# A change to a kernel

A Trainium2 kernel in Tile. Each change is traced through the code before it is run; then its result is given, and at the end why.

## The inputs

The reference program's inputs, by name, type and shape:

~~~text
x: float32 [8, 256, 512]
ctx_2048: float32 [8, 256, 512]
mask_BxSxS2_ff0: float32 [8, 256, 256]
g_xattn: float32 [1]
g_ffn: float32 [1]
L0_xattn_wq: float32 [512, 512]
L0_xattn_bq: float32 [512]
L0_xattn_wk: float32 [512, 512]
L0_xattn_bk: float32 [512]
L0_xattn_wv: float32 [512, 512]
L0_xattn_bv: float32 [512]
L0_xattn_wo: float32 [512, 512]
L0_xattn_bo: float32 [512]
L0_ffn_w_gate: float32 [1408, 512]
L0_ffn_w_up: float32 [1408, 512]
L0_ffn_w_down: float32 [512, 1408]
L0_ffn_up_reorder_index: int32 [512]
L0_ffn_down_reorder_index: int32 [1408]
~~~

## The kernel

This version passes the check below.

~~~python
from contextlib import ExitStack
from functools import partial
import concourse.bass as bass
import concourse.tile as tile
from concourse import mybir
from concourse.masks import make_identity
from concourse._compat import with_exitstack
F32 = mybir.dt.float32
BF16 = mybir.dt.bfloat16
FP8 = mybir.dt.float8e4
I32 = mybir.dt.int32
U32 = mybir.dt.uint32
AF = mybir.ActivationFunctionType
ALU = mybir.AluOpType
AX = mybir.AxisListType
PSUM = bass.MemoryType.PSUM
DRAM = bass.MemoryType.DRAM
P = 128
MAGIC = 12582912.0
LN_EPS = 1e-5
Q_EPS = 1e-8
R127 = 1.0 / 127.0
R448 = 1.0 / 448.0
F8_MAX = 240.0
UNIT = 1.0 / (F8_MAX / 2) ** 2
@with_exitstack
def tile_flamingo_block(
    ctx: ExitStack,
    tc: tile.TileContext,
    x: bass.AP,
    cond: bass.AP,
    mask: bass.AP,
    g_xattn: bass.AP,
    g_ffn: bass.AP,
    wq: bass.AP,
    bq: bass.AP,
    wk: bass.AP,
    bk: bass.AP,
    wv: bass.AP,
    bv: bass.AP,
    wo: bass.AP,
    bo: bass.AP,
    w_gate: bass.AP,
    w_up: bass.AP,
    w_down: bass.AP,
    up_idx: bass.AP,
    down_idx: bass.AP,
    out: bass.AP,
):
    nc = tc.nc
    B, S, C = x.shape
    L = cond.shape[1]
    I = w_gate.shape[0]
    H = 16
    D = C // H
    KC = C // P
    IC = I // P
    TPB = S // P
    LC = L // P
    NT = B * TPB
    HPC = P // D
    ISD = float(1.0 / (D ** 0.5))
    ICH = [(s, min(512, I - s)) for s in range(0, I, 512)]
    xf = x.rearrange("b s c -> (b s) c")
    of = out.rearrange("b s c -> (b s) c")
    const = ctx.enter_context(tc.tile_pool(name="const", bufs=1))
    dram = ctx.enter_context(tc.tile_pool(name="dram", bufs=1, space=DRAM))
    def ctile(shape, name, dt=F32):
        return const.tile(shape, dt, tag=name, name=name)
    x_sb = ctile([P, NT, C], "x_sb")
    def load_x(b):
        nc.sync.dma_start(
            x_sb[:, b * TPB : (b + 1) * TPB, :], x[b].rearrange("(t p) c -> p t c", p=P)
        )
    bq_c = ctile([P, KC], "bq_c")
    nc.scalar.dma_start(bq_c, bq.rearrange("(k p) -> p k", p=P))
    bk_c = ctile([P, KC], "bk_c")
    nc.scalar.dma_start(bk_c, bk.rearrange("(k p) -> p k", p=P))
    bv_b = ctile([P, C], "bv_b")
    nc.scalar.dma_start(bv_b, bv.partition_broadcast(P))
    bo_b = ctile([P, C], "bo_b")
    nc.scalar.dma_start(bo_b, bo.partition_broadcast(P))
    gate = ctile([P, 2], "gate")
    nc.scalar.dma_start(gate[:, 0:1], g_xattn.partition_broadcast(P))
    nc.scalar.dma_start(gate[:, 1:2], g_ffn.partition_broadcast(P))
    d_i = ctile([P, IC], "d_i", I32)
    nc.scalar.dma_start(d_i, down_idx.rearrange("(k p) -> p k", p=P))
    u_i = ctile([P, KC], "u_i", I32)
    nc.scalar.dma_start(u_i, up_idx.rearrange("(k p) -> p k", p=P))
    ident = ctile([P, P], "ident")
    make_identity(nc, ident)
    ident_b = ctile([P, P], "ident_b", BF16)
    nc.vector.tensor_copy(ident_b, ident)
    zeros = ctile([P, IC], "zeros")
    nc.vector.memset(zeros, 0.0)
    ones = ctile([P, 1], "ones")
    nc.vector.memset(ones, 1.0)
    dd_i = ctile([P, IC], "dd_i", I32)
    for k in range(IC):
        nc.gpsimd.indirect_dma_start(
            out=dd_i[:, k : k + 1],
            out_offset=None,
            in_=down_idx.rearrange("(r e) -> r e", e=1),
            in_offset=bass.IndirectOffsetOnAxis(ap=d_i[:, k : k + 1].bitcast(U32), axis=0),
        )
    wT = {n: ctile([P, KC, I], f"{n}T", BF16) for n in ("gate", "up")}
    wdT = ctile([P, IC, C], "wdT", BF16)
    s_w = {n: ctile([P, IC], f"s_{n}") for n in ("gate", "up")}
    s_d = ctile([P, KC], "s_d")
    mu_b = ctile([P, C], "mu_b")
    md_b = ctile([P, I], "md_b", BF16)
    mx2 = ctile([P, NT], "mx2")
    var2 = ctile([P, NT], "var2")
    scr_w = {
        n: dram.tile([C, I], BF16, tag=f"scr_{n}", name=f"scr_{n}") for n in ("gate", "up")
    }
    scr_d = dram.tile([I, C], BF16, tag="scr_d", name="scr_d")
    held_u = dram.tile([C, 1], F32, tag="held_u", name="held_u")
    held_d = dram.tile([I, 1], F32, tag="held_d", name="held_d")
    scr_x = [dram.tile([C, S], BF16, tag=f"scr_x{b}", name=f"scr_x{b}") for b in range(B)]
    def fp8_grid(rp, src, rs, dst, n, name):
        v = rp.tile([P, n], F32, tag="r_v", name=f"v_{name}")
        nc.scalar.activation(v, src, AF.Identity, scale=rs)
        a = rp.tile([P, n], FP8, tag="r_a", name=f"a_{name}")
        nc.scalar.activation(a, v, AF.Abs, scale=0.5, saturate=False)
        q = rp.tile([P, n], FP8, tag="r_q", name=f"q_{name}")
        nc.vector.tensor_scalar(q, v, F8_MAX, -F8_MAX, ALU.min, ALU.max, saturate=False)
        nc.vector.scalar_tensor_tensor(dst, a, F8_MAX / 2, q, ALU.max, ALU.mult)
    def scale_of(pool, mx, s, name):
        nc.vector.tensor_scalar(s, mx, R448, None, ALU.mult)
        rs = pool.tile([P, s.shape[-1]], F32, tag="rs", name=f"rs_{name}")
        nc.vector.reciprocal(rs, s)
        return rs
    def int8_scale(pool, mx, s, name):
        nc.vector.tensor_scalar(s, mx, R127, Q_EPS, ALU.mult, ALU.max)
        rs = pool.tile([P, s.shape[-1]], F32, tag="rs8", name=f"rs8_{name}")
        nc.vector.reciprocal(rs, s)
        return rs
    def absmax(dst, src):
        nc.vector.tensor_reduce(dst, src, AX.X, ALU.max, apply_absolute_value=True)
    with ExitStack() as actx:
        wp = actx.enter_context(tc.tile_pool(name="wp", bufs=1))
        ld = actx.enter_context(tc.tile_pool(name="ld", bufs=2))
        kv = actx.enter_context(tc.tile_pool(name="kv", bufs=2))
        at = actx.enter_context(tc.tile_pool(name="at", bufs=2))
        rp = actx.enter_context(tc.tile_pool(name="rp", bufs=2))
        one = actx.enter_context(tc.tile_pool(name="one", bufs=1))
        sm = actx.enter_context(tc.tile_pool(name="sm", bufs=4))
        ps_s = actx.enter_context(tc.tile_pool(name="ps_s", bufs=1, space=PSUM))
        ps_t = actx.enter_context(tc.tile_pool(name="ps_t", bufs=2, space=PSUM))
        ps_o = actx.enter_context(tc.tile_pool(name="ps_o", bufs=1, space=PSUM))
        ps_m = actx.enter_context(tc.tile_pool(name="ps_m", bufs=3, space=PSUM))
        def bank(name, dt=F32):
            n = 512 if dt == F32 else 1024
            return ps_m.tile([P, n], dt, tag="m", name=name)
        mv1 = wp.tile([P, NT, 2], F32, tag="mv1", name="mv1")
        rstd1, nmean1, sx, rsx, qa, qb = (
            wp.tile([P, NT], F32, tag=n, name=n)
            for n in ("rstd1", "nmean1", "sx", "rsx", "qa", "qb")
        )
        def norm_stats(t):
            st = sm.tile([P, 6], F32, tag="st", name=f"st1_{t}")
            nc.vector.bn_stats(st, x_sb[:, t, :])
            nc.vector.bn_aggr(mv1[:, t, :], st)
        def norm_rstd(t0, t1):
            ts = slice(t0, t1)
            nc.vector.tensor_scalar(rstd1[:, ts], mv1[:, ts, 1], LN_EPS, None, ALU.add)
            nc.scalar.activation(rstd1[:, ts], rstd1[:, ts], AF.Sqrt)
            nc.vector.reciprocal(rstd1[:, ts], rstd1[:, ts])
            nc.vector.tensor_scalar(nmean1[:, ts], mv1[:, ts, 0], -1.0, None, ALU.mult)
        def norm_max(t):
            xc = rp.tile([P, C], F32, tag="r_v", name=f"xc_{t}")
            nc.scalar.activation(xc, x_sb[:, t, :], AF.Identity, bias=nmean1[:, t : t + 1])
            absmax(sx[:, t : t + 1], xc)
        def norm_scales(t0, t1):
            ts = slice(t0, t1)
            nc.vector.tensor_tensor(sx[:, ts], sx[:, ts], rstd1[:, ts], ALU.mult)
            nc.vector.tensor_scalar(sx[:, ts], sx[:, ts], R127, Q_EPS, ALU.mult, ALU.max)
            nc.vector.reciprocal(rsx[:, ts], sx[:, ts])
            nc.vector.tensor_tensor(qa[:, ts], rsx[:, ts], rstd1[:, ts], ALU.mult)
            nc.vector.tensor_tensor(qb[:, ts], qa[:, ts], nmean1[:, ts], ALU.mult)
        def norm_steps(t0, t1):
            steps = [partial(norm_stats, t) for t in range(t0, t1)]
            steps += [partial(norm_rstd, t0, t1)]
            steps += [partial(norm_max, t) for t in range(t0, t1)]
            return steps + [partial(norm_scales, t0, t1)]
        wT8 = {}
        s8 = {}
        for n, w in (("q", wq), ("o", wo)):
            wT8[n] = wp.tile([P, KC, C], BF16, tag=f"w{n}T", name=f"w{n}T")
            s8[n] = wp.tile([P, KC], F32, tag=f"s_{n}", name=f"s_{n}")
        wTf = {n: wp.tile([P, KC, C], F32, tag=f"w{n}T", name=f"w{n}T") for n in ("k", "v")}
        def load_fp32(n, w, tag):
            halves = []
            for i in range(2):
                wr = kv.tile([P, 2, C], F32, tag=tag, name=f"wr_{n}{i}")
                nc.sync.dma_start(
                    wr, w[i * 2 * P : (i + 1) * 2 * P, :].rearrange("(k p) c -> p k c", p=P)
                )
                halves.append(wr)
            return halves
        def prep_fp32(n, halves):
            for k in range(KC):
                wr = halves[k // 2][:, k % 2, :]
                pt = bank(f"pt_{n}{k}")
                for cc in range(KC):
                    nc.tensor.transpose(
                        pt[:, cc * P : (cc + 1) * P], wr[:, cc * P : (cc + 1) * P], ident
                    )
                nc.scalar.copy(
                    wTf[n][:, :, k * P : (k + 1) * P], pt.rearrange("p (c o) -> p c o", o=P)
                )
        def round_int8(src, rs, dst, name):
            w = rp.tile([P, C], F32, tag="r_w", name=f"ri_{name}")
            nc.vector.tensor_scalar(w, src, rs, MAGIC, ALU.mult, ALU.add)
            nc.vector.tensor_scalar(dst, w, -MAGIC, None, ALU.add)
        def transpose_bf16(src, dst, n, name):
            pt = bank(f"tb_{name}", BF16)
            for k in range(n):
                nc.tensor.transpose(
                    pt[:, k * P : (k + 1) * P], src[:, k * P : (k + 1) * P], ident_b
                )
            nc.any.tensor_copy(dst, pt[:, : n * P].rearrange("p (k o) -> p k o", o=P))
        def prep_int8(n, w):
            for k in range(KC):
                wr = ld.tile([P, C], F32, tag="wr", name=f"wr_{n}{k}", bufs=2)
                nc.sync.dma_start(wr, w[k * P : (k + 1) * P, :])
                sk = s8[n][:, k : k + 1]
                absmax(sk, wr)
                rs = int8_scale(sm, sk, sk, f"w{n}{k}")
                qw = at.tile([P, C], BF16, tag="q8", name=f"qw_{n}{k}")
                round_int8(wr, rs, qw, f"w{n}{k}")
                transpose_bf16(qw, wT8[n][:, :, k * P : (k + 1) * P], KC, f"w{n}{k}")
        def row_bcast(dst, cols, name):
            n = cols.shape[-1]
            for k0 in range(0, n, 4):
                m = min(4, n - k0)
                pb = bank(f"rb_{name}{k0}")
                for k in range(m):
                    nc.tensor.matmul(
                        pb[:, k * P : (k + 1) * P],
                        cols[:, k0 + k : k0 + k + 1].to_broadcast([P, P]),
                        ident,
                        start=True,
                        stop=True,
                    )
                nc.vector.tensor_copy(dst[:, k0 * P : (k0 + m) * P], pb[:, : m * P])
        def mark_held(table, idx, n_idx):
            ins = nc.gpsimd.dma_start(
                table.rearrange("(k p) e -> p (k e)", p=P), zeros[:, :n_idx]
            )
            tc.keep_in_program_order(ins)
            for k in range(n_idx):
                nc.gpsimd.indirect_dma_start(
                    out=table[:, :],
                    out_offset=bass.IndirectOffsetOnAxis(
                        ap=idx[:, k : k + 1].bitcast(U32), axis=0
                    ),
                    in_=ones,
                    in_offset=None,
                )
        def load_held():
            nc.sync.dma_start(mu_b, held_u.rearrange("c e -> (c e)").partition_broadcast(P))
            md_f = one.tile([P, I], F32, tag="wd", name="md_f")
            nc.sync.dma_start(md_f, held_d.rearrange("c e -> (c e)").partition_broadcast(P))
            nc.vector.tensor_copy(md_b, md_f)
        def prep_up(n, w, k):
            wr = ld.tile([P, C], F32, tag="wr", name=f"wr_{n}{k}", bufs=2)
            nc.gpsimd.indirect_dma_start(
                out=wr,
                out_offset=None,
                in_=w,
                in_offset=bass.IndirectOffsetOnAxis(ap=dd_i[:, k : k + 1].bitcast(U32), axis=0),
            )
            nc.gpsimd.tensor_tensor(wr, wr, mu_b, ALU.mult)
            mx = sm.tile([P, 1], F32, tag="mx", name=f"mx_{n}{k}")
            absmax(mx, wr)
            rs = scale_of(sm, mx, s_w[n][:, k : k + 1], f"{n}{k}")
            qw = at.tile([P, C], BF16, tag="q8", name=f"q_{n}{k}")
            fp8_grid(rp, wr, rs, qw, C, f"{n}{k}")
            transpose_bf16(qw, wT[n][:, :, k * P : (k + 1) * P], KC, f"{n}{k}")
        def gather_up(n):
            nc.sync.dma_start(scr_w[n].rearrange("(k p) i -> p k i", p=P), wT[n])
            for k in range(KC):
                nc.gpsimd.indirect_dma_start(
                    out=wT[n][:, k, :],
                    out_offset=None,
                    in_=scr_w[n][:, :],
                    in_offset=bass.IndirectOffsetOnAxis(ap=u_i[:, k : k + 1].bitcast(U32), axis=0),
                )
        def prep_down(k):
            wr = one.tile([P, I], F32, tag="wd", name=f"wd_{k}")
            nc.sync.dma_start(wr, w_down[k * P : (k + 1) * P, :])
            nc.vector.tensor_tensor(wr, wr, md_b, ALU.mult)
            mx = sm.tile([P, 1], F32, tag="mx", name=f"mx_d{k}")
            absmax(mx, wr)
            rs = scale_of(sm, mx, s_d[:, k : k + 1], f"d{k}")
            for s0, n in ICH:
                qw = at.tile([P, 512], BF16, tag="q8", name=f"q_d{k}_{s0}")
                fp8_grid(rp, wr[:, s0 : s0 + n], rs, qw[:, :n], n, f"d{k}_{s0}")
                transpose_bf16(
                    qw,
                    wdT[:, s0 // P : (s0 + n) // P, k * P : (k + 1) * P],
                    n // P,
                    f"d{k}_{s0}",
                )
        def gather_down():
            nc.sync.dma_start(scr_d.rearrange("(k p) o -> p k o", p=P), wdT)
            for k in range(IC):
                nc.gpsimd.indirect_dma_start(
                    out=wdT[:, k, :],
                    out_offset=None,
                    in_=scr_d[:, :],
                    in_offset=bass.IndirectOffsetOnAxis(ap=d_i[:, k : k + 1].bitcast(U32), axis=0),
                )
        def load_batch(b):
            cr = ld.tile([P, LC, C], F32, tag="cr", name=f"cr_{b}", bufs=1)
            nc.sync.dma_start(cr, cond[b].rearrange("(t p) c -> p t c", p=P))
            mk = ld.tile([P, TPB, L], F32, tag="mk", name=f"mk_{b}")
            nc.sync.dma_start(mk, mask[b].rearrange("(t p) l -> p t l", p=P))
            return cr, mk
        def project_kv(b, cr):
            cT = ld.tile([P, KC, L], F32, tag="cT", name=f"cT_{b}", bufs=1)
            kT = kv.tile([P, KC, L], F32, tag="kT", name=f"kT_{b}")
            v = kv.tile([P, LC, C], F32, tag="v", name=f"v_{b}")
            def transposed(lt):
                pt = bank(f"ct_{b}_{lt}")
                for cc in range(KC):
                    nc.tensor.transpose(
                        pt[:, cc * P : (cc + 1) * P], cr[:, lt, cc * P : (cc + 1) * P], ident
                    )
                nc.scalar.copy(
                    cT[:, :, lt * P : (lt + 1) * P], pt.rearrange("p (c o) -> p c o", o=P)
                )
            def keys(oc):
                pk = bank(f"pk_{b}_{oc}")
                for cc in range(KC):
                    nc.tensor.matmul(
                        pk[:, :L],
                        wTf["k"][:, cc, oc * P : (oc + 1) * P],
                        cT[:, cc, :],
                        start=(cc == 0),
                        stop=(cc == KC - 1),
                    )
                nc.scalar.activation(
                    kT[:, oc, :], pk[:, :L], AF.Identity, bias=bk_c[:, oc : oc + 1]
                )
            def values(lt):
                pv = bank(f"pv_{b}_{lt}")
                for cc in range(KC):
                    nc.tensor.matmul(
                        pv,
                        cT[:, cc, lt * P : (lt + 1) * P],
                        wTf["v"][:, cc, :],
                        start=(cc == 0),
                        stop=(cc == KC - 1),
                    )
                nc.vector.tensor_tensor(v[:, lt, :], pv, bv_b, ALU.add)
            steps = [partial(transposed, lt) for lt in range(LC)]
            steps += [partial(keys, oc) for oc in range(KC)]
            steps += [partial(values, lt) for lt in range(LC)]
            return kT, v, steps
        def project_q(b):
            qT = kv.tile([P, KC, S], F32, tag="qT", name=f"qT_{b}")
            qxT = at.tile([P, KC, S], BF16, tag="qxT", name=f"qxT_{b}")
            sxb = one.tile([P, S], F32, tag="sxb", name=f"sxb_{b}")
            def rows():
                pt = bank(f"qt_{b}", BF16)
                for nt in range(TPB):
                    t = b * TPB + nt
                    xc = rp.tile([P, C], F32, tag="r_v", name=f"xq_{t}")
                    nc.scalar.activation(
                        xc,
                        x_sb[:, t, :],
                        AF.Identity,
                        bias=qb[:, t : t + 1],
                        scale=qa[:, t : t + 1],
                    )
                    qx = at.tile([P, C], BF16, tag="q8", name=f"qx_{t}")
                    nc.vector.tensor_scalar(qx, xc, MAGIC, -MAGIC, ALU.add, ALU.add)
                    for cc in range(KC):
                        nc.tensor.transpose(
                            pt[:, cc * S + nt * P : cc * S + (nt + 1) * P],
                            qx[:, cc * P : (cc + 1) * P],
                            ident_b,
                        )
                nc.any.tensor_copy(qxT, pt.rearrange("p (c n) -> p c n", n=S))
                row_bcast(sxb, sx[:, b * TPB : (b + 1) * TPB], f"sx{b}")
            def queries(oc):
                pq = bank(f"pq_{b}_{oc}")
                for cc in range(KC):
                    nc.tensor.matmul(
                        pq[:, :S],
                        wT8["q"][:, cc, oc * P : (oc + 1) * P],
                        qxT[:, cc, :],
                        start=(cc == 0),
                        stop=(cc == KC - 1),
                    )
                nc.vector.scalar_tensor_tensor(
                    qT[:, oc, :], pq[:, :S], s8["q"][:, oc : oc + 1], sxb, ALU.mult, ALU.mult
                )
                nc.gpsimd.tensor_scalar(
                    qT[:, oc, :], qT[:, oc, :], bq_c[:, oc : oc + 1], ISD, ALU.add, ALU.mult
                )
            return qT, [rows] + [partial(queries, oc) for oc in range(KC)]
        def attention(b, qT, kT, v, mk, others):
            o = kv.tile([P, TPB, C], F32, tag="o", name=f"o_{b}")
            sums = sm.tile([P, TPB, H], F32, tag="sums", name=f"sums_{b}", bufs=2)
            rsum = sm.tile([P, TPB, H], F32, tag="rsum", name=f"rsum_{b}", bufs=2)
            probs, probsT, poT = {}, {}, {}
            NP = H // 2
            PPC = HPC // 2
            def in_turn(first, ins):
                if not first:
                    tc.keep_in_program_order(ins)
            def scores(i):
                heads = (2 * i, 2 * i + 1)
                both = ps_s.tile([P, 2, TPB, L], F32, tag="s", name=f"s_{b}_{i}")
                pss = {h: both[:, h % 2] for h in heads}
                for nt in range(TPB):
                    for h in heads:
                        oc, r0 = h // HPC, (h % HPC) * D
                        ins = nc.tensor.matmul(
                            pss[h][:, nt, :],
                            qT[r0 : r0 + D, oc, nt * P : (nt + 1) * P],
                            kT[r0 : r0 + D, oc, :],
                            start=True,
                            stop=True,
                        )
                        in_turn(nt == 0 and h == heads[0], ins)
                for h in heads:
                    sn = at.tile([P, TPB, L], F32, tag="sn", name=f"sn_{b}_{h}")
                    pr = at.tile([P, TPB, L], F32, tag="pr", name=f"pr_{b}_{h}", bufs=4)
                    nm = sm.tile([P, TPB], F32, tag="nm", name=f"nm_{b}_{h}")
                    for nt in range(TPB):
                        nc.vector.tensor_tensor_reduce(
                            out=sn[:, nt, :],
                            in0=pss[h][:, nt, :],
                            in1=mk[:, nt, :],
                            scale=-1.0,
                            scalar=3.0e38,
                            op0=ALU.add,
                            op1=ALU.min,
                            accum_out=nm[:, nt : nt + 1],
                        )
                        nc.scalar.activation(
                            pr[:, nt, :],
                            sn[:, nt, :],
                            AF.Exp,
                            bias=nm[:, nt : nt + 1],
                            scale=-1.0,
                            accum_out=sums[:, nt, h : h + 1],
                        )
                    probs[h] = pr
            def transposed(i):
                for h in (2 * i, 2 * i + 1):
                    pr = probs.pop(h)
                    pst = ps_t.tile([P, LC, S], F32, tag="t", name=f"t_{b}_{h}")
                    for nt in range(TPB):
                        for lc in range(LC):
                            nc.tensor.transpose(
                                pst[:, lc, nt * P : (nt + 1) * P],
                                pr[:, nt, lc * P : (lc + 1) * P],
                                ident,
                            )
                    pT = at.tile([P, LC, S], F32, tag="pT", name=f"pT_{b}_{h}", bufs=4)
                    if h % 2:
                        nc.scalar.copy(pT, pst)
                    else:
                        nc.vector.tensor_copy(pT, pst)
                    probsT[h] = pT
            def weighted(i):
                heads = (2 * i + 1, 2 * i)
                oc = i // PPC
                if i % PPC == 0:
                    poT[oc] = ps_o.tile([P, S], F32, tag="o", name=f"poT_{b}_{oc}")
                for lc in range(LC):
                    for h in heads:
                        r0 = (h % HPC) * D
                        ins = nc.tensor.matmul(
                            poT[oc][r0 : r0 + D, :],
                            v[:, lc, h * D : (h + 1) * D],
                            probsT[h][:, lc, :],
                            start=(lc == 0),
                            stop=(lc == LC - 1),
                        )
                        in_turn(lc == 0 and h == heads[0], ins)
                for h in heads:
                    del probsT[h]
            def normalised(oc):
                oT = at.tile([P, S], F32, tag="oT", name=f"oT_{b}_{oc}")
                nc.scalar.copy(oT, poT.pop(oc))
                po = bank(f"po_{b}_{oc}")
                for nt in range(TPB):
                    nc.tensor.transpose(
                        po[:, nt * P : (nt + 1) * P], oT[:, nt * P : (nt + 1) * P], ident
                    )
                hs = slice(oc * HPC, (oc + 1) * HPC)
                nc.vector.reciprocal(rsum[:, :, hs], sums[:, :, hs])
                for nt in range(TPB):
                    nc.vector.tensor_tensor(
                        o[:, nt, oc * P : (oc + 1) * P].rearrange("p (h d) -> p h d", d=D),
                        po[:, nt * P : (nt + 1) * P].rearrange("p (h d) -> p h d", d=D),
                        rsum[:, nt, hs].unsqueeze(2).to_broadcast([P, HPC, D]),
                        ALU.mult,
                    )
            last = NP + 2
            given = 0
            for i in range(last + 1):
                if i < NP:
                    scores(i)
                if 0 <= i - 1 < NP:
                    transposed(i - 1)
                if 0 <= i - 2 < NP:
                    weighted(i - 2)
                    if (i - 2) % PPC == PPC - 1:
                        normalised((i - 2) // PPC)
                upto = len(others) * (i + 1) // (last + 1)
                for f in others[given:upto]:
                    f()
                given = upto
            return o
        def project_out(b, o):
            so = sm.tile([P, TPB], F32, tag="so", name=f"so_{b}")
            qoT = at.tile([P, KC, S], BF16, tag="qxT", name=f"qoT_{b}")
            def rows():
                mx = sm.tile([P, TPB], F32, tag="mxo", name=f"mxo_{b}")
                absmax(mx, o)
                rs = int8_scale(sm, mx, so, f"o{b}")
                pt = bank(f"ot_{b}", BF16)
                for nt in range(TPB):
                    qo = at.tile([P, C], BF16, tag="q8", name=f"qo_{b}_{nt}")
                    round_int8(o[:, nt, :], rs[:, nt : nt + 1], qo, f"o{b}_{nt}")
                    for cc in range(KC):
                        nc.tensor.transpose(
                            pt[:, cc * S + nt * P : cc * S + (nt + 1) * P],
                            qo[:, cc * P : (cc + 1) * P],
                            ident_b,
                        )
                nc.any.tensor_copy(qoT, pt.rearrange("p (c n) -> p c n", n=S))
            def product(nt):
                t = b * TPB + nt
                py = bank(f"py_{t}")
                for cc in range(KC):
                    nc.tensor.matmul(
                        py,
                        qoT[:, cc, nt * P : (nt + 1) * P],
                        wT8["o"][:, cc, :],
                        start=(cc == 0),
                        stop=(cc == KC - 1),
                    )
                y = rp.tile([P, C], F32, tag="r_v", name=f"y_{t}")
                nc.vector.scalar_tensor_tensor(
                    y, py, so[:, nt : nt + 1], so_b, ALU.mult, ALU.mult
                )
                nc.gpsimd.tensor_tensor(x_sb[:, t, :], x_sb[:, t, :], bo_b, ALU.add)
                nc.gpsimd.tensor_tensor(x_sb[:, t, :], x_sb[:, t, :], y, ALU.add)
            return [rows] + [partial(product, nt) for nt in range(TPB)]
        def quantise_x2(b):
            xT = at.tile([P, KC, S], BF16, tag="x2T", name=f"x2T_{b}")
            def rows(nt):
                t = b * TPB + nt
                st = sm.tile([P, 6], F32, tag="st", name=f"st2_{t}")
                nc.vector.bn_stats(st, x_sb[:, t, :])
                mv = sm.tile([P, 2], F32, tag="mv", name=f"mv2_{t}")
                nc.vector.bn_aggr(mv, st)
                nc.vector.tensor_copy(var2[:, t : t + 1], mv[:, 1:2])
                xm = one.tile([P, C], F32, tag="xm", name=f"xm_{t}")
                nc.vector.scalar_tensor_tensor(
                    xm, x_sb[:, t, :], mv[:, 0:1], mu_b, ALU.subtract, ALU.mult
                )
                mx = sm.tile([P, 1], F32, tag="mx", name=f"mx2_{t}")
                absmax(mx, xm)
                rs = scale_of(sm, mx, mx2[:, t : t + 1], f"x2_{t}")
                q2 = at.tile([P, C], BF16, tag="q8", name=f"q2_{t}")
                fp8_grid(rp, xm, rs, q2, C, f"x2_{t}")
                transpose_bf16(q2, xT[:, :, nt * P : (nt + 1) * P], KC, f"x2_{t}")
            def store():
                nc.sync.dma_start(scr_x[b].rearrange("(k p) n -> p k n", p=P), xT)
            return [partial(rows, nt) for nt in range(TPB)] + [store]
        cr, mk = load_batch(0)
        halves_k = load_fp32("k", wk, "o")
        halves_v = load_fp32("v", wv, "qT")
        load_x(0)
        prep_fp32("k", halves_k)
        prep_fp32("v", halves_v)
        kT, v, steps = project_kv(0, cr)
        for f in steps:
            f()
        for f in norm_steps(0, TPB):
            f()
        prep_int8("q", wq)
        qT, steps = project_q(0)
        for f in steps:
            f()
        for b in range(1, B):
            load_x(b)
        mark_held(held_u, u_i, KC)
        mark_held(held_d, d_i, IC)
        load_held()
        tg = wp.tile([P, 2], F32, tag="tg", name="tg")
        nc.scalar.activation(tg, gate, AF.Tanh)
        nc.vector.tensor_copy(gate, tg)
        def out_scales():
            row_bcast(so_b, s8["o"], "so")
            nc.vector.tensor_scalar(so_b, so_b, gate[:, 0:1], None, ALU.mult)
            nc.vector.tensor_scalar(bo_b, bo_b, gate[:, 0:1], None, ALU.mult)
        so_b = wp.tile([P, C], F32, tag="so_b", name="so_b")
        start = norm_steps(TPB, NT) + [partial(prep_int8, "o", wo), out_scales]
        pieces = [partial(prep_up, "gate", w_gate, k) for k in range(IC)]
        pieces += [partial(gather_up, "gate")]
        pieces += [partial(prep_up, "up", w_up, k) for k in range(IC)]
        pieces += [partial(gather_up, "up")]
        pieces += [partial(prep_down, k) for k in range(KC)] + [gather_down]
        after = start
        for b in range(B):
            n0, n1 = (len(pieces) * i // (B - 1) for i in (b, b + 1))
            others = after + pieces[n0:n1]
            if b + 1 < B:
                cr, mk_next = load_batch(b + 1)
                kT_next, v_next, kv_steps = project_kv(b + 1, cr)
                qT_next, q_steps = project_q(b + 1)
                others = after + kv_steps + q_steps + pieces[n0:n1]
            o = attention(b, qT, kT, v, mk, others)
            after = project_out(b, o) + quantise_x2(b)
            if b + 1 < B:
                qT, kT, v, mk = qT_next, kT_next, v_next, mk_next
        for f in after:
            f()
    with ExitStack() as fctx:
        fp = fctx.enter_context(tc.tile_pool(name="fp", bufs=1))
        fx = fctx.enter_context(tc.tile_pool(name="fx", bufs=3))
        fw = fctx.enter_context(tc.tile_pool(name="fw", bufs=2))
        fs = fctx.enter_context(tc.tile_pool(name="fs", bufs=4))
        ps_g = fctx.enter_context(tc.tile_pool(name="ps_g", bufs=1, space=PSUM))
        ps_q = fctx.enter_context(tc.tile_pool(name="ps_q", bufs=2, space=PSUM))
        ps_y = fctx.enter_context(tc.tile_pool(name="ps_y", bufs=2, space=PSUM))
        def row_bcast_f(dst, cols, name):
            n = cols.shape[-1]
            for k0 in range(0, n, 4):
                m = min(4, n - k0)
                pb = ps_y.tile([P, C], F32, tag="y", name=f"rb_{name}{k0}")
                for k in range(m):
                    nc.tensor.matmul(
                        pb[:, k * P : (k + 1) * P],
                        cols[:, k0 + k : k0 + k + 1].to_broadcast([P, P]),
                        ident,
                        start=True,
                        stop=True,
                    )
                nc.vector.tensor_copy(dst[:, k0 * P : (k0 + m) * P], pb[:, : m * P])
        sw_b = {}
        for n in ("gate", "up"):
            sw_b[n] = fp.tile([P, I], F32, tag=f"sb_{n}", name=f"sb_{n}")
            row_bcast_f(sw_b[n], s_w[n], n)
        sd_b = fp.tile([P, C], F32, tag="sd_b", name="sd_b")
        row_bcast_f(sd_b, s_d, "sd")
        nc.vector.tensor_scalar(sd_b, sd_b, gate[:, 1:2], None, ALU.mult)
        s_x = fp.tile([P, NT], F32, tag="s_x", name="s_x")
        nc.vector.tensor_scalar(s_x, var2, LN_EPS, None, ALU.add)
        nc.scalar.activation(s_x, s_x, AF.Sqrt)
        nc.vector.reciprocal(s_x, s_x)
        nc.vector.scalar_tensor_tensor(s_x, mx2, UNIT, s_x, ALU.mult, ALU.mult)
        HI = I // 2
        QI = HI // 2
        for b in range(B):
            xg = fx.tile([P, KC, S], BF16, tag="xg", name=f"xg_{b}")
            for k in range(KC):
                nc.gpsimd.indirect_dma_start(
                    out=xg[:, k, :],
                    out_offset=None,
                    in_=scr_x[b][:, :],
                    in_offset=bass.IndirectOffsetOnAxis(ap=u_i[:, k : k + 1].bitcast(U32), axis=0),
                )
            for nt in range(TPB):
                t = b * TPB + nt
                tt = fw.tile([P, I], F32, tag="tt", name=f"tt_{t}")
                for half in range(2):
                    ph = {}
                    for n in ("gate", "up"):
                        ph[n] = ps_g.tile([P, 2, 512], F32, tag=n, name=f"p_{n}_{t}_{half}")
                        for j in range(2):
                            c0 = half * HI + j * QI
                            for k in range(KC):
                                nc.tensor.matmul(
                                    ph[n][:, j, :QI],
                                    xg[:, k, nt * P : (nt + 1) * P],
                                    wT[n][:, k, c0 : c0 + QI],
                                    start=(k == 0),
                                    stop=(k == KC - 1),
                                )
                    cols = slice(half * HI, (half + 1) * HI)
                    def two(a):
                        return a.rearrange("p (j q) -> p j q", q=QI)
                    gs = fw.tile([P, HI], F32, tag="gs", name=f"gs_{t}_{half}")
                    nc.vector.scalar_tensor_tensor(
                        two(gs),
                        ph["gate"][:, :, :QI],
                        s_x[:, t : t + 1],
                        two(sw_b["gate"][:, cols]),
                        ALU.mult,
                        ALU.mult,
                    )
                    sl = fw.tile([P, HI], F32, tag="sl", name=f"sl_{t}_{half}")
                    nc.scalar.activation(sl, gs, AF.Silu)
                    nc.gpsimd.tensor_tensor(sl, sl, sw_b["up"][:, cols], ALU.mult)
                    nc.vector.scalar_tensor_tensor(
                        two(tt[:, cols]),
                        ph["up"][:, :, :QI],
                        s_x[:, t : t + 1],
                        two(sl),
                        ALU.mult,
                        ALU.mult,
                    )
                mx = fs.tile([P, 1], F32, tag="mx", name=f"mxt_{t}")
                absmax(mx, tt)
                st = fs.tile([P, 1], F32, tag="st", name=f"st_{t}")
                rs = scale_of(fs, mx, st, f"t_{t}")
                qt = fw.tile([P, I], BF16, tag="qt", name=f"qt_{t}")
                fp8_grid(fw, tt, rs, qt, I, f"t_{t}")
                qT = fw.tile([P, IC, P], BF16, tag="qT", name=f"qtT_{t}")
                for k0 in range(0, IC, 8):
                    m = min(8, IC - k0)
                    pt = ps_q.tile([P, 8, P], BF16, tag="q", name=f"ptq_{t}_{k0}")
                    for k in range(m):
                        nc.tensor.transpose(
                            pt[:, k, :], qt[:, (k0 + k) * P : (k0 + k + 1) * P], ident_b
                        )
                    nc.scalar.copy(qT[:, k0 : k0 + m, :], pt[:, :m, :])
                py = ps_y.tile([P, C], F32, tag="y", name=f"yp_{t}")
                for k in range(IC):
                    nc.tensor.matmul(
                        py, qT[:, k, :], wdT[:, k, :], start=(k == 0), stop=(k == IC - 1)
                    )
                sy = fs.tile([P, 1], F32, tag="sy", name=f"sy_{t}")
                nc.vector.tensor_scalar(sy, st, UNIT, None, ALU.mult)
                yo = fw.tile([P, C], F32, tag="yo", name=f"yo_{t}")
                nc.vector.scalar_tensor_tensor(yo, py, sy, sd_b, ALU.mult, ALU.mult)
                nc.gpsimd.tensor_tensor(yo, yo, x_sb[:, t, :], ALU.add)
                nc.sync.dma_start(of[t * P : (t + 1) * P, :], yo)
_INS = [
    "x",
    "ctx_2048",
    "mask_BxSxS2_ff0",
    "g_xattn",
    "g_ffn",
    "L0_xattn_wq",
    "L0_xattn_bq",
    "L0_xattn_wk",
    "L0_xattn_bk",
    "L0_xattn_wv",
    "L0_xattn_bv",
    "L0_xattn_wo",
    "L0_xattn_bo",
    "L0_ffn_w_gate",
    "L0_ffn_w_up",
    "L0_ffn_w_down",
    "L0_ffn_up_reorder_index",
    "L0_ffn_down_reorder_index",
]
_OUTS = [((8, 256, 512), "float32")]
def kernel(**inputs):
    import numpy as _np
    import concourse.bacc as _bacc
    import concourse.tile as _tile
    from concourse import mybir as _mybir
    from concourse.bass_utils import run_bass_kernel_spmd as _run
    nc = _bacc.Bacc("TRN2", target_bir_lowering=False, num_devices=1)
    arrays, args = {}, []
    for name in _INS:
        a = _np.ascontiguousarray(inputs[name])
        arrays[f"in_{name}_dram"] = a
        args.append(
            nc.dram_tensor(
                f"in_{name}_dram", a.shape, _mybir.dt.from_np(a.dtype), kind="ExternalInput"
            ).ap()
        )
    for i, (shape, dtype) in enumerate(_OUTS):
        dt = _mybir.dt.from_np(_np.dtype(dtype))
        args.append(nc.dram_tensor(f"out_{i}_dram", shape, dt, kind="ExternalOutput").ap())
    with _tile.TileContext(nc) as tc:
        tile_flamingo_block(tc, *args)
    r = _run(nc, [arrays], core_ids=[0])
    got = tuple(r.results[0][f"out_{i}_dram"] for i in range(len(_OUTS)))
    return got[0]
~~~

## The check

Each version is built for the chip and then run in the instruction-level simulator with its race detector on. The run must end, and the outputs must be finite and agree with the reference within bounds. A version can fail by a data race, a semaphore race, a deadlock, NaN or inf, wrong values, a read of memory that it has not written, or a refusal by the build. The simulator fills memory that was never written with NaN and refuses most reads of bytes that still belong to an earlier tile. Tile gives a tile its slot at its first write; tiles of one tag take their slots in the order in which the code first writes them, while other ready work may be reordered; a deadlock over slots is found when the kernel is built. The race detector takes semaphore waits and drains, with what follows from them, as order. Queue order serves between TensorE's matmuls and transposes, except in the row-tile case below; on another engine it does not order a compute instruction's write after an earlier compute instruction's read, whatever the distance. It also counts as data races, when nothing orders them, two engines on one PSUM bank and 32-partition quadrant, reads included; two matmuls from different row tiles of one tiling mode into one bank and quadrant; and two Pool instructions in which different Q7 cores both read or both write the same 16 partitions, the cores being counted from each operand's start partition. A wait on an engine's compute instruction covers its earlier compute instructions. Most reads of SBUF or PSUM bytes last written under another tensor's name are refused, padding included.

## Change 1, to the kernel above

~~~diff
--- before.py
+++ after.py
@@ -221,10 +221,15 @@
                     pt[:, k * P : (k + 1) * P], src[:, k * P : (k + 1) * P], ident_b
                 )
             nc.any.tensor_copy(dst, pt[:, : n * P].rearrange("p (k o) -> p k o", o=P))
-        def prep_int8(n, w):
+        def load_int8(n, w, tag):
+            tiles = []
             for k in range(KC):
-                wr = ld.tile([P, C], F32, tag="wr", name=f"wr_{n}{k}", bufs=2)
+                wr = at.tile([P, C], F32, tag=tag, name=f"wr_{n}{k}", bufs=4)
                 nc.sync.dma_start(wr, w[k * P : (k + 1) * P, :])
+                tiles.append(wr)
+            return tiles
+        def prep_int8(n, tiles):
+            for k, wr in enumerate(tiles):
                 sk = s8[n][:, k : k + 1]
                 absmax(sk, wr)
                 rs = int8_scale(sm, sk, sk, f"w{n}{k}")
@@ -580,21 +585,26 @@
             return [partial(rows, nt) for nt in range(TPB)] + [store]
         cr, mk = load_batch(0)
         halves_k = load_fp32("k", wk, "o")
+        load_x(0)
         halves_v = load_fp32("v", wv, "qT")
-        load_x(0)
+        tiles_q = load_int8("q", wq, "pr")
+        tiles_o = load_int8("o", wo, "pT")
+        for b in range(1, B):
+            load_x(b)
         prep_fp32("k", halves_k)
-        prep_fp32("v", halves_v)
-        kT, v, steps = project_kv(0, cr)
-        for f in steps:
-            f()
         for f in norm_steps(0, TPB):
             f()
-        prep_int8("q", wq)
-        qT, steps = project_q(0)
-        for f in steps:
+        kT, v, steps = project_kv(0, cr)
+        for f in steps[: LC + KC]:
             f()
-        for b in range(1, B):
-            load_x(b)
+        prep_int8("q", tiles_q)
+        qT, q_steps = project_q(0)
+        for f in q_steps:
+            f()
+        prep_fp32("v", halves_v)
+        for f in steps[LC + KC :]:
+            f()
+        prep_int8("o", tiles_o)
         mark_held(held_u, u_i, KC)
         mark_held(held_d, d_i, IC)
         load_held()
@@ -606,7 +616,7 @@
             nc.vector.tensor_scalar(so_b, so_b, gate[:, 0:1], None, ALU.mult)
             nc.vector.tensor_scalar(bo_b, bo_b, gate[:, 0:1], None, ALU.mult)
         so_b = wp.tile([P, C], F32, tag="so_b", name="so_b")
-        start = norm_steps(TPB, NT) + [partial(prep_int8, "o", wo), out_scales]
+        start = norm_steps(TPB, NT) + [out_scales]
         pieces = [partial(prep_up, "gate", w_gate, k) for k in range(IC)]
         pieces += [partial(gather_up, "gate")]
         pieces += [partial(prep_up, "up", w_up, k) for k in range(IC)]
~~~

### Trace

1. The hunks in order.
 - Hunk 1: `load_int8` writes four `[P, C]` F32 tiles per weight from pool `at`, under a given tag, `bufs=4`. `prep_int8` now takes those tiles instead of loading `ld` tag `wr`.
 - Hunk 2, loads: `load_x(0)` moves between the k and v loads. `load_int8("q", wq, "pr")`, `load_int8("o", wo, "pT")` and the later `load_x(b)` are issued early.
 - Hunk 2, compute: `norm_steps(0, TPB)` precedes `project_kv` steps. Steps `[: LC + KC]` run first, then `prep_int8("q", ...)`, then `project_q(0)`, then `prep_fp32("v", halves_v)`, then the remaining steps, then `prep_int8("o", ...)`. Tags touched include `qT`, `m`, `cT`, `q8`, `r_v`.
 - Hunk 3: `start` loses the o preparation and keeps `out_scales`.

2. Shapes. The output is (8, 256, 512), so B=8, S=256, C=512, KC=4, TPB=2. For L, `ps_s` holds `[P, 2, TPB, L]` F32, and `ps_t` two tiles, `ps_o` one and `ps_m` three. With L=256 that is 2+2+1+3 = 8 banks, which fits exactly the 8 banks of 2 KiB that the Trainium skill's PSUM page gives. LC=2 follows. The name of the mask does not state L, but the finding below does not rest on it.

3. Do the new tiles enlarge tags `pr` and `pT`? A loaded tile is 512*4 = 2048 bytes. `pr` is `[P, 2, 256]` F32, 2048 bytes, and `pT` is `[P, 2, 256]` F32, 2048 bytes. Both tags already have `bufs=4`. `ld` tag `wr` stays for `prep_up`. There is no growth.

4. Do `pr` and `pT` wait on anything later than their first attention use? `wr_q0..3` fill the four `pr` slots. Their readers are `absmax` and `round_int8` in `prep_int8("q")`, before `attention(0)`. `wr_o0..3` fill `pT`, and `prep_int8("o")` reads them before attention too. Program order alone lets every slot be released before `pr_0_0` and `pT_0_0`, if that code is reached.

5. Does `norm_steps(0, TPB)` read `x_sb` before it is loaded? `load_x(0)` writes `x_sb[:, 0:2, :]` and stands earlier. The later `load_x(b)` for b=1..7 write other row blocks, t=2..15. This closes on the DMA-written bytes of `x_sb` itself.

6. Do the split `project_kv` steps keep their operands? The list is 2 `transposed`, 4 `keys`, 2 `values`. `steps[: LC + KC]` is the first six: they write `cT`, read `wTf["k"]` (filled by `prep_fp32("k")`) and write `kT`. The last two read `wTf["v"]` and come after `prep_fp32("v")`. `cT_0` stays live meanwhile; `cT_1` is written only in attention's steps. No unwritten read appears here.

7. Which slots does `qT` use? `load_fp32("v", wv, "qT")` makes `wr_v0` and `wr_v1`, each `kv.tile([P, 2, C], F32, tag="qT")`, 4096 bytes. Pool `kv` has `bufs=2`, so `qT` has two slots. First writes, in code order: `wr_v0` takes slot 0, `wr_v1` slot 1. Third is `qT_0`, whose `kv.tile` call sits in `project_q(0)` and whose first write is in `queries(0)`: `nc.vector.scalar_tensor_tensor(qT[:, oc, :], pq[:, :S], ...)`.

8. When are `wr_v0` and `wr_v1` released? Their only readers are the transposes in `prep_fp32("v", halves_v)`. k=0 and k=1 read `wr_v0`; k=2 and k=3 read `wr_v1`. In the new order that call stands after `for f in q_steps: f()`. So `qT_0` needs a slot whose readers stand later in the code than its own first write. Before the change `prep_fp32("v", ...)` stood before `project_q(0)`.

9. Can reordering rescue it? Ready work may be taken ahead of a blocked write, so the question is whether the transposes of `wr_v0` can become ready while `qT_0` is blocked. They write `pt_v0` and `pt_v1`, each a `bank(...)` tile, tag `m` of `ps_m`, `bufs=3`. Tiles of a tag are first written in code order, so `pt_v0` must follow every `m` tile of `project_q(0)`.

10. The `m` tiles there, by hand. `rows` takes `qt_0`, released by the copy to `qxT`, and `rb_sx00`, released by the copy into `sxb`. Neither touches `qT`, so both are freed. Then:
 - `queries(0)`: four matmuls fill `pq_0_0`, first `m` slot. Its reader is the `scalar_tensor_tensor` writing `qT[:, 0, :]`, blocked on a `qT` slot.
 - `queries(1)`: `pq_0_1` takes a second slot. Its reader writes `qT[:, 1, :]` of the same tile, which has no slot.
 - `queries(2)`: `pq_0_2` takes the third slot, with its reader blocked likewise.
 - `queries(3)`: `pq_0_3` needs a fourth slot while `m` has three. It is blocked.
 - `prep_fp32("v")`: `pt_v0` comes after `pq_0_3` in tag order. It is blocked.

11. The cycle in full: `qT_0` waits for the release of `wr_v0`, that release waits for the transposes into `pt_v0` and `pt_v1`, `pt_v0` waits behind `pq_0_3`, `pq_0_3` waits for the release of one of `pq_0_0..2`, and that release waits for the write to `qT_0`.

12. Does any choice of schedule avoid it? One fewer `pq` tile in flight would not help, since `pq_0_3` must be written before `pt_v0` and at most three `m` tiles are live, yet none of `pq_0_0..2` can be read without `qT_0`. Could `qT_0` be written before `wr_v1` occupies its slot? The tag order is `wr_v0`, `wr_v1`, `qT_0`, so no. The cycle stands on every order.

13. Remaining places. In tag `o`, `wr_k0` and `wr_k1` are read by `prep_fp32("k")` before `o_0`; it closes. Tag `q8` (`bufs=2`) is used by `qw_q*` then `qx_*`, each consumed by a transpose at once. `prep_int8("o")` writes `s8["o"]` before `out_scales` reads it in attention 0; that order holds. The operands of `load_int8` are plain F32 HBM to SBUF copies on the sync queue without a cast, legal for it under the Trainium skill's DMA page.

14. Weighing: one fault, certain on every schedule and met while slots are allocated, before any instruction runs. Races or value errors would need a built kernel. The forecast is a slot deadlock found by the build, at the first write of `qT_0`, with the two `qT` slots held by the v weight halves and the three `m` banks by `pq_0_0..2`.

Verdict before the run: it deadlocks (chance of passing: 3 in 100).

### Result

The version deadlocked.

~~~text
DeadlockException: Deadlock detected!
Tile wr_gate2_1158 (needed by I-1161, InstDMACopy from kernel.py::274) is waiting for a slot of tag 'wr' of pool 'ld' (bufs=2); all of that tag's slots are held by wr_gate0_1110, wr_gate1_1134.
Tile qw_o2_487 (needed by I-490, InstTensorScalarPtr from kernel.py::216) is waiting for a slot of tag 'q8' of pool 'at' (bufs=2); all of that tag's slots are held by qw_o0_459, qw_o1_473.
Tile qT_0_366 (needed by I-396, InstTensorScalarPtr from kernel.py::404) is waiting for a slot of tag 'qT' of pool 'kv' (bufs=2); all of that tag's slots are held by wr_v0_199, wr_v1_201.
Tile pq_0_3_412 (needed by I-413, InstMatmult from kernel.py::397) is waiting for a slot of tag 'm' of pool 'ps_m' (bufs=3); all of that tag's slots are held by pq_0_0_391, pq_0_1_398, pq_0_2_405.
Tile cr_2_1209 (needed by I-1210, InstDMACopy from kernel.py::323) is waiting for a slot of tag 'cr' of pool 'ld' (bufs=1); all of that tag's slots are held by cr_1_566.
Tile mk_2_1211 (needed by I-1212, InstDMACopy from kernel.py::325) is waiting for a slot of tag 'mk' of pool 'ld' (bufs=2); all of that tag's slots are held by mk_0_192, mk_1_568.
If the tiles on a line above must be live at the same time, raise bufs= for their tag or give some of them another tag.
  line 791, in kernel: with _tile.TileContext(nc) as tc:
~~~

## Trying a fix

Step 11 found this cycle. The message has qT_0_366 waiting on wr_v0_199 and wr_v1_201, and pq_0_3_412 waiting on pq_0_0_391, pq_0_1_398 and pq_0_2_405. The v halves need slots whose next tile is written only after prep_fp32("v"); tag "v" gives them.

~~~diff
--- before.py
+++ after.py
@@ -587,5 +587,5 @@
         halves_k = load_fp32("k", wk, "o")
         load_x(0)
-        halves_v = load_fp32("v", wv, "qT")
+        halves_v = load_fp32("v", wv, "v")
         tiles_q = load_int8("q", wq, "pr")
         tiles_o = load_int8("o", wo, "pT")
~~~

Tag qT is then free for qT_0, so the pq tiles drain and pt_v0 gets a bank. The first write of v_0 stands after prep_fp32("v"), so its slot is released earlier in the code. With L=256, v_0 and a weight half both take 4096 bytes per partition, so the pool should not grow. The remaining risk is a second fault hidden by the failed build, in the q and o loads under pr and pT; their readers stand before attention, so it looks small. Chance of passing: 91 in 100.

The patched version passed the check.

The pass confirms that the build completes and the check is met with the v halves in tag `v`; the patched version was not run on a chip. The patch cures the fault and keeps the change's whole order. It adds no wait for `v_0`, whose matmuls need all those transposes through `wTf["v"]` anyway. Moving `prep_fp32("v", halves_v)` ahead of `q_steps` is another place, but gives up part of the reordering.

## Why change 1 failed

The rule that decides the case is stated with the check: a tile gets its slot at its first write, and tiles of one tag are first written in code order. Before the change the same two `qT` loads were safe, because `prep_fp32("v", halves_v)`, their only reader, stood before `project_q(0)` and so ahead of the `pq` tiles in tag `m`.

On a chip. The build stops while the instructions are being ordered, so no program exists and nothing reaches a chip.

The trace in hindsight. The forecast was right, and by the real cause. Steps 7 to 11 decided it, and they hold. Step 12's argument that no other order escapes rests on the tag orders; the build's deadlock agrees with it but shows only the order that the build tried. The patched version passed with the compute order of the change intact, so only the tag of the v halves had to differ. Step 2's L=256 was inferred, as the trace said, and the finding does not rest on it.

To carry over. When a change moves the last reader of a staged tile past the first write of a later tile of the same tag, count that tag's slots, and check whether the reader also needs a slot of another tag, here the PSUM tag `m`, that is held by work waiting for the first.
